# A change to a kernel

A Trainium2 kernel in raw Bass. Each change is traced through the code before it is run; then its result is given, and at the end why.

## The inputs

From the reference program:

~~~python
kernel_name = 'mk_hybrid_d2_jaxref_r8_12bae8'
~~~

The reference program's inputs, by name, type and shape:

~~~text
L0_attn_a_x: float32 [2, 512, 512]
L0_attn_a_w_q: float32 [512, 512]
L0_attn_a_w_k: float32 [512, 512]
L0_attn_a_w_v: float32 [512, 512]
L0_attn_a_w_o: float32 [512, 512]
L0_attn_b_W_in: float32 [2048, 512]
L0_attn_b_conv_w: float32 [1024, 4]
L0_attn_b_conv_b: float32 [1024]
L0_attn_b_W_x: float32 [64, 1024]
L0_attn_b_W_dt: float32 [1024, 32]
L0_attn_b_b_dt: float32 [1024]
L0_attn_b_A_log: float32 [1024, 16]
L0_attn_b_D: float32 [1024]
L0_attn_b_W_out: float32 [512, 1024]
L0_ffn_w_gate: float32 [1376, 512]
L0_ffn_b_gate: float32 [1376]
L0_ffn_w_up: float32 [1376, 512]
L0_ffn_b_up: float32 [1376]
L0_ffn_w_down: float32 [512, 1376]
L0_ffn_b_down: float32 [512]
L1_attn_a_wq: float32 [4096, 512]
L1_attn_a_wk: float32 [1024, 512]
L1_attn_a_wv: float32 [1024, 512]
L1_attn_a_wo: float32 [512, 4096]
L1_attn_b_w_gate: float32 [1376, 512]
L1_attn_b_w_up: float32 [1376, 512]
L1_attn_b_w_down: float32 [512, 1376]
L1_ffn_route_w: float32 [8, 512]
L1_ffn_A: float32 [8, 16, 512]
L1_ffn_Bw: float32 [8, 512, 16]
~~~

## The kernel

This version passes the check below. Parts that the changes do not touch are left out, as marked.

~~~python
from contextlib import ExitStack
import numpy as np
import concourse.bass as bass
from concourse import mybir
F32 = mybir.dt.float32
F32R = mybir.dt.float32r
I32 = mybir.dt.int32
BF16 = mybir.dt.bfloat16
ALU = mybir.AluOpType
ACT = mybir.ActivationFunctionType
AX = mybir.AxisListType
P = 128
B, L, H = 2, 512, 512
TT, HC = L // P, H // P
INTER = 1376
FK = -(-INTER // P)
D_IN, N_ST, R_DT, K_CONV = 1024, 16, 32, 4
DT = D_IN // P
A_HEADS, A_DK = 32, 16
# ... lines 20 to 23 left out
EW = E * R_LORA + E
A_QUADS = A_HEADS // 4
A_ROWS = 3 * A_DK
A_LAG = 6
A_SLOTS = 4
A_VW = 32
# ... lines 30 to 35 left out
HL = L // 2
QS = 8
NG = 4
# ... lines 39 to 45 stand in the diff
    names += [("gv", i) for i in range(2 * HC)] + [("gk", g) for g in range(G_KV)]
    names += [(w, h) for h in range(G_KV * G_REP) for w in ("gq", "go")]
    names += [(w, j, c) for j in range(len(TK_W)) for w in ("tg", "tu") for c in range(HC)]
    names += [("td", k) for k in range(FK)]
    return names
UNIT_AT = {n: i for i, n in enumerate(unit_names())}
def schedule():
    s = []
    def ffn(b):
        s = []
        for k in range(FK + 1):
            s += [("fproj", b, k), ("fmul", b, k)] if k < FK else []
            s += [("fdown", b, k - 1)] if k else []
        return s
    def scan(b):
        return [("scan", b, half, i, q) for half in range(2) for i in range(DT) for q in range(N_ST // QS)]
    def back(b):
        return [("mback", b, i) for i in range(DT + 1)]
    def front(b):
        return [("mproj", b), ("mssm", b), ("mturn", b)]
    def mix(a, c):
        out, done = [], 0
        for n, item in enumerate(a):
            out.append(item)
            want = (n + 1) * len(c) // len(a)
# ... lines 71 to 92 stand in the diff
        return [("fg", item[2]), ("fu", item[2])]
    if kind == "fdown":
        return [("fd", item[2])]
    if kind == "mproj":
        return [("mx", i) for i in range(DT)]
    if kind == "mback":
        i = item[2]
        return ([("mg", i)] if i < DT else []) + ([("mo", i - 1)] if i else [])
    if kind == "gqa":
        out = [("gv", i) for i in range(2 * HC)] + [("gk", 0), ("gq", 0), ("gq", 1)]
# ... lines 103 to 110 left out
    if kind == "topk":
        return [(w, j, c) for j in range(len(TK_W)) for w in ("tg", "tu") for c in range(HC)] + [("td", k) for k in range(FK)]
    return []
def scan_group(b, half, i, g):
    return ((2 * b + half) * DT + i) * (N_ST // NG) + g
def columns(widths):
    at, out = 0, {}
    for name, w in widths:
        out[name] = (at, at + w)
        at += w
    return out, at
# ... lines 122 to 128 stand in the diff
a_scores a_max a_max_split a_max_turned a_max_rows a_max_in_0 a_max_in_1 a_ones_in a_scores_T a_exp a_values a_quad_kept a_quad_turned a_normed o_turned o_hi o_lo a_out
f_gate f_up f_gated f_mul f_split f_acc
m_proj m_pad_zero m_pad m_conv m_silu m_ssm m_ssm_kept m_rms_in m_rms_sqrt m_rows m_turned m_rows_kept m_bc_out m_bc_in_0 m_bc_in_1
m_dt_pre m_dt_exp m_dt_ln m_dt_clip m_dt_sub m_dtx m_dA m_u m_h m_hc m_y m_y_kept
g_v g_v_kept g_k g_q g_swap g_cos g_rot g_roped g_q_high g_k_split g_q_split g_scores g_shift g_exp g_inv g_p g_turned g_pT_act g_pT_dve
# ... lines 134 to 136 left out
""".split()
def added_by_row(items):
    per = dict(attn_out=TT, gqa=TT * G_KV, lora=TT, topk=TT)
    total, done = 0, {}
    for it in items:
# ... lines 142 to 145 left out
        done[it[1]] = total if n else done.get(it[1], 0)
    return done
def hybrid_layers(nc, x_d, units_d, const_d, small_d, bdown_d, out_d):
    items = schedule()
    order = [u for it in items for u in item_units(it)]
    down_units = [u for u, name in enumerate(order) if name[0] in ("fd", "mo", "td")]
    row_done = added_by_row(items)
    first_unit, n = [], 0
    for it in items:
        first_unit.append(n)
        n += len(item_units(it))
    with ExitStack() as ctx:
        def sb(name, shape, dt=F32):
            return ctx.enter_context(nc.sbuf_tensor(name, shape, dt))
# ... lines 160 to 166 stand in the diff
        const = sb("const_sb", [P, CONST_W])
        small = sb("small_sb", [P, SMALL_W])
        bdown = sb("bdown", [P, H])
        ident_r = sb("ident_r", [P, P], F32R)
        mask_r = sb("mask_r", [P, P], F32R)
        ra_hi = sb("ra_hi", [P, HC * EW], F32R)
        ra_lo = sb("ra_lo", [P, HC * EW], F32R)
        negA = sb("negA", [P, DT * N_ST])
        eps = sb("eps", [P, 2])
        x = sb("x_sb", [P, B, TT, H])
        hT_hi = sb("hT_hi", [P, B, HC, L], F32R)
        hT_lo = sb("hT_lo", [P, B, HC, L], F32R)
# ... lines 179 to 183 left out
        sd = sb("sd", [P, TT])
# ... lines 185 to 191 left out
        def cut(stage, words, parts=1, dt=F32):
            at = cuts.get(stage, 0)
# ... lines 194 to 199 left out
        a_v = cut("a", TT * A_HEADS * A_VW, TT)
        a_q, a_k = cut("a", A_SLOTS * 1024, 2 * A_SLOTS, F32R), cut("a", A_SLOTS * 1024, 2 * A_SLOTS, F32R)
        a_hi, a_lo = a_q[:, 2 * A_SLOTS - 2:], a_k[:, 2 * A_SLOTS - 2:]
# ... lines 203 to 207 left out
        a_quad = cut("a", L)
# ... lines 209 to 223 left out
        g_v = cut("g", TT * 1024, TT)
# ... lines 225 to 247 left out
        l_whT = cut("l", L)
        l_eq, l_rank, l_hot = cut("l", TT * E, TT), cut("l", TT * E, TT), cut("l", TT * E, TT)
        l_max, l_first = cut("l", TT), cut("l", TT)
        ps = ctx.enter_context(nc.psum_tensor("ps", [P, 8, 512], F32))
        def col(name, lo=0, hi=None):
            a, b = (CONST if name in CONST else SMALL)[name]
            t = const if name in CONST else small
            return t[:, a + lo:(a + hi if hi is not None else b)]
# ... lines 256 to 262 stand in the diff
            def did(ins, sem=None):
                sem = step if sem is None else sem
                ins.then_inc(sem, 1)
                made[sem.name] = made.get(sem.name, 0) + 1
                eng.wait_ge(sem, made[sem.name])
            def go(ins, sem=None):
                sem = step if sem is None else sem
                ins.then_inc(sem, 1)
                made[sem.name] = made.get(sem.name, 0) + 1
            def own(sem, back):
                if made.get(sem.name, 0) > back:
                    eng.wait_ge(sem, made[sem.name] - back)
            def need(sem, k=1):
                seen[sem.name] = seen.get(sem.name, 0) + k
                eng.wait_ge(sem, seen[sem.name])
            def reuse(name, sem, depth=1, step=1):
                uses[name] = uses.get(name, 0) + 1
                if uses[name] > depth:
                    eng.wait_ge(sem, step * (uses[name] - depth))
# ... lines 282 to 287 left out
            return dict(did=did, go=go, own=own, need=need, reuse=reuse, f_reuse=f_reuse, skip_f=skip_f)
        block = ctx.enter_context(nc.Block())
# ... lines 290 to 296 stand in the diff
                while at["u"] < min(upto, len(order)):
                    u = at["u"]
                    if u >= RING_IN:
                        sp.wait_ge(s["unit_split"], u - RING_IN + 1)
                    sp.dma_start(w_in[:, u % RING_IN], units_d[UNIT_AT[order[u]]]).then_inc(unit_in[u % RING_IN], 16)
                    at["u"] += 1
            def load_bc(b, half, q):
                for r in (q * QS, q * QS + 4, N_ST + q * QS, N_ST + q * QS + 4):
                    sp.dma_start(m_bc[:, r:r + 4], bc_d[b, r:r + 4, half * HL:(half + 1) * HL].partition_broadcast(P))\
                        .then_inc(bc_in[q], 16)
            def load_quad(b, j):
                before = A_QUADS * b + j - A_SLOTS
# ... lines 309 to 345 stand in the diff
                        sp.dma_start(a_k[row:row + 2].bitcast(F32), a_quad[0:2].unsqueeze(1).broadcast_to([2, 2 * A_SLOTS, L]))\
                            .then_inc(s["a_ones_in"], 16)
                    for j in range(A_QUADS):
                        at_q = j % A_SLOTS * 2
                        c["need"](s["a_max_rows"])
                        for h in range(2):
                            row = h * 64 + A_ROWS
                            sp.dma_start(a_q[row:row + 2, at_q:at_q + 2].rearrange("p s t -> p (s t)").bitcast(F32),
                                         a_max_T[16 * h:16 * h + 16, j % 2]).then_inc(max_in[j % 2], 16)
                        if 1 <= j and j + A_SLOTS - 1 < A_QUADS:
                            load_quad(b, j + A_SLOTS - 1)
                elif it[0] == "mturn":
                    c["need"](s["m_rows_kept"])
                    sp.dma_start(bc_d[b], m_ssmT[R_DT:R_DT + 2 * N_ST, :]).then_inc(s["m_bc_out"], 16)
                    sp.wait_ge(s["m_bc_out"], 16 * (b + 1))
                    load_bc(b, 0, 0)
                    load_bc(b, 0, 1)
                elif it[0] == "scan" and it[2:] in ((0, DT - 1, 1), (1, 0, 0)):
                    load_units(first_unit[n] + RING_IN)
                    left = it[4] * QS // NG
                    sp.wait_ge(s["m_u"], (2 * b + 1) * DT * N_ST // NG - left)
                    sp.wait_ge(s["m_hc"], (2 * b + 1) * DT * N_ST // NG - left)
# ... lines 368 to 371 left out
            for b in range(B):
                sp.wait_ge(s["x_added"], row_done[b])
                sp.dma_start(out_d[b].rearrange("(t p) h -> p t h", p=P), x[:, b]).then_inc(s["x_out"], 16)
            sp.wait_ge(s["x_out"], 16 * B)
        @block.gpsimd
        def _(pool):
            c = counting(pool)
            need = c["need"]
            at, ropes = {"u": 0}, {"all": 0, "q": 0}
            pool.wait_ge(s["const_in"], 16)
# ... lines 382 to 388 left out
                    c["did"](nc.gpsimd.tensor_scalar(w_hi[:, r], raw, 1.0, 1.0, ALU.mult, ALU.mult), s["unit_hi"])
                    c["did"](nc.gpsimd.tensor_tensor(w_lo[:, r], raw, w_hi[:, r].bitcast(F32), ALU.subtract), s["unit_split"])
                    at["u"] += 1
            for n, it in enumerate(items):
# ... lines 393 to 396 left out
                        c["did"](nc.gpsimd.tensor_tensor(k_s[:, t], k_u[:, t], k_abs[:, t], ALU.mult), s["k_masked"])
                    split_units(first_unit[n] + len(item_units(it)))
                elif it[0] == "gqa":
                    names = item_units(it)
                    for k, name in enumerate(names):
# ... lines 402 to 406 left out
                        c["did"](nc.gpsimd.tensor_tensor(sw, sw, col("sin"), ALU.mult), s["g_rot"])
                        ropes["all"] += 1
                        if name[0] == "gq":
                            need(s["g_q_high"])
                            r = ropes["q"] % 2
                            c["did"](nc.gpsimd.tensor_tensor(g_q_lo[:, r], g_qk[:, r], g_q_hi[:, r].bitcast(F32), ALU.subtract), s["g_q_split"])
                            ropes["q"] += 1
                    split_units(first_unit[n] + len(names))
                else:
                    split_units(first_unit[n] + len(item_units(it)))
        @block.tensor
        def _(pe):
            c = counting(pe)
# ... lines 420 to 426 stand in the diff
                drains[sem.name] = drains.get(sem.name, 0) + 1
                drained[bank] = (sem, drains[sem.name])
                return ps[:, bank]
            def mm(out, lhsT, rhs, start, stop, sem=None):
                ins = T.matmul(out, lhsT, rhs, start=start, stop=stop)
                if sem is not None:
                    ins.then_inc(sem, 1)
                elif at["owed"]:
                    ins.then_inc(s["unit_used"], at["owed"])
                    at["owed"] = 0
            def mm3(out, lhi, llo, rhi, rlo, start, stop, sem=None):
                mm(out, llo, rhi, start, False)
                mm(out, lhi, rlo, False, False)
                mm(out, lhi, rhi, False, stop, sem)
            def turn(out, in_, sem=None):
                ins = T.transpose(out, in_, ident)
                if sem is not None:
                    ins.then_inc(sem, 1)
            def unit(name, ahead=0):
                u = at["u"] + ahead
                assert order[u] == name, (order[u], name)
                pe.wait_ge(s["unit_split"], u + 1)
                return w_hi[:, u % RING], w_lo[:, u % RING]
# ... lines 450 to 464 stand in the diff
                        k == 0, k == HC - 1, sem if k == HC - 1 else None)
            def turn_tiles(src, turned, drain):
                for k in range(HC):
# ... lines 468 to 483 stand in the diff
                if b == 0:
                    need(s["a_kept_ones"], 2 * TT)
                def maxima(k):
                    j, bank = k // TT - 1, 6 + (k // TT - 1) % 2
                    if k % TT == 0 and 0 <= j < A_QUADS:
                        need(s["a_max_split"])
                        turn(claim(bank, s["a_max_rows"])[0:32, 0:P], a_max_hl[:, j % 2].bitcast(F32), s["a_max_turned"])
                def scores(k, pair):
                    j, r = k // TT, k % TT
# ... lines 493 to 499 stand in the diff
                    for h in range(2):
                        rows_in = slice(64 * h, 64 * h + A_ROWS)
                        mm(ps[:, bank + h], a_q[rows_in, slot, r * P:(r + 1) * P], a_k[rows_in, slot], True, True, s["a_scores"] if h else None)
                def scores_T(k, pair):
                    j, r = k // TT, k % TT
                    if not 0 <= k < TT * A_QUADS:
                        return
                    if k == 0 and pair == 0:
                        at["ones"] += 32
                        pe.wait_ge(s["a_ones_in"], at["ones"])
                    if r == 0 and pair == 0:
                        at["maxima"][j % 2] += 32
                        pe.wait_ge(max_in[j % 2], at["maxima"][j % 2])
                    slot = j % A_SLOTS * 2 + pair
# ... lines 514 to 537 left out
            def attn_out(b):
# ... lines 539 to 554 left out
            def fproj(b, k):
                project(claim(4, s["f_gated"]), ("fg", k), b, s["f_gate"])
                project(claim(5, s["f_mul"]), ("fu", k), b, s["f_up"])
            def fdown(b, k):
                down(("fd", k), k, FK - 1, s["f_split"], s["f_acc"])
            def mproj(b):
                for i in range(DT):
# ... lines 562 to 567 stand in the diff
                        mm(ps[:, 6, t * 64:(t + 1) * 64], m_xs[:, i, t * P:(t + 1) * P], col("W_x", i * 64, (i + 1) * 64),
                           i == 0, i == DT - 1, s["m_ssm"] if (t, i) == (TT - 1, DT - 1) else None)
            def mturn(b):
                need(s["m_rows"])
                o = claim(7, s["m_rows_kept"])
# ... lines 573 to 576 left out
            def scan(b, half, i, q):
                def time_steps(i):
                    o = claim(6, s["m_dt_clip"])
                    for r in range(2):
                        mm(o[:, r * HL:(r + 1) * HL], col("W_dt", (i + r) * P, (i + r + 1) * P)[0:R_DT],
                           m_ssmT[0:R_DT, half * HL:(half + 1) * HL], True, True, s["m_dt_pre"] if r else None)
                if (half, i, q) == (0, 0, 0):
                    scan_first(b)
                if (i, q) == (0, 0):
                    time_steps(0)
                if q == 0:
                    if i % 2 and i + 1 < DT:
                        time_steps(i + 1)
                    claim(7, s["m_y_kept"])
                for g in range(q * QS // NG, (q + 1) * QS // NG):
                    need(s["m_hc"])
                    slot = scan_group(b, half, i, g) % G_RING * NG
                    for r in range(NG):
                        st = g * NG + r
                        mm(ps[:, 7, 0:HL], ident, m_st[:, slot + r, 1:SEG], st == 0, st == N_ST - 1, s["m_y"] if r == NG - 1 else None)
            def mback(b, i):
                if i < DT:
                    project(claim(4 + i % 2, s["f_gated"]), ("mg", i), b, s["f_gate"])
                    drains[s["f_mul"].name] += 1
# ... lines 601 to 609 stand in the diff
                    drains["g_swap"] += 1
                    drained[bank] = (s["g_swap"], drains["g_swap"])
                    return o
                project(claim_rope(3), ("gk", 0), b, s["g_k"])
                project(claim_rope(7), ("gq", 0), b, s["g_q"])
                project(claim_rope(7), ("gq", 1), b, s["g_q"])
                need(s["g_v_kept"], 2 * TT)
                def scores(h):
# ... lines 618 to 622 left out
                    for t in range(TT):
                        bank, at_s = g_bank[t]
# ... lines 625 to 678 left out
            def lora(b):
                for t in range(TT):
# ... lines 681 to 686 stand in the diff
                o = claim(6, s["l_kept"])
                for t in range(TT):
                    turn(o[:, t * P:(t + 1) * P], l_wh[:, t], s["l_turned"] if t == TT - 1 else None)
                need(s["l_kept"])
                for t in range(TT):
                    mm(claim(t, s["x_added"]), l_whT[:, t * P:(t + 1) * P], col("Bw"), True, True, s["l_out"])
            def topk(b):
# ... lines 694 to 700 stand in the diff
                    if k < FK:
                        kp = min(P, INTER - k * P)
                        o = claim(4 + k % 2, s["k_lo"])
                        for t in range(TT):
# ... lines 705 to 717 stand in the diff
        def _(act):
            c = counting(act, s["act_step"])
# ... lines 720 to 741 stand in the diff
                        need(s["a_max_turned"])
                        reuse(f"max_in{j % 2}", max_in[j % 2], 1, 2 * 16)
                        go(A(a_max_T[0:32, j % 2], ps[0:32, bank, 0:P], ACT.Copy), s["a_max_rows"])
                for k in range(TT * A_QUADS + A_LAG + 3):
                    kQ = k - A_LAG - 5
                    if kQ >= 0 and kQ % TT == 0:
                        quad = kQ // TT
                        act.wait_ge(s["a_values"], TT * (A_QUADS * b + quad + 1))
                        reuse("a_quad", s["a_quad_turned"])
                        go(A(a_quad, ps[:, 6 + quad % 2], ACT.Copy), s["a_quad_kept"])
# ... lines 752 to 761 left out
            def attn_out(b):
# ... lines 763 to 765 left out
            def fmul(b, k):
# ... lines 767 to 769 left out
            def mproj(b):
# ... lines 771 to 779 left out
            def mssm(b):
                need(s["m_rms_in"])
                did(A(m_rms, m_rms, ACT.Sqrt, bias=eps[:, 1:2]), s["m_rms_sqrt"])
            def mturn(b):
                need(s["m_turned"])
                did(A(m_ssmT[0:64, :], ps[0:64, 7], ACT.Copy), s["m_rows_kept"])
            def scan(b, half, i, q):
                def time_steps(i):
                    need(s["m_dt_pre"])
                    reuse("m_e", s["m_dt_sub"])
                    for r in range(2):
# ... lines 791 to 796 stand in the diff
                    need(s["m_dtx"])
                for g in range(q * QS // NG, (q + 1) * QS // NG):
                    n = scan_group(b, half, i, g)
                    if n >= 2:
                        act.wait_ge(s["m_h"], n - 1)
                    for r in range(NG):
                        st = i * N_ST + g * NG + r
                        go(A(m_dA[:, n % 2 * NG + r, 1:SEG], m_dt[:, i % 4], ACT.Exp, scale=negA[:, st:st + 1]), s["m_dA"])
                if q == 0 and i % 2 and i + 1 < DT:
                    time_steps(i + 1)
# ... lines 807 to 811 left out
            def gqa(b):
# ... lines 813 to 816 left out
                def swap(bank):
# ... lines 818 to 823 left out
                def exp(t):
                    bank, at_s = g_bank[t]
# ... lines 826 to 870 left out
            def lora(b):
                need(s["l_turned"])
                did(A(l_whT, ps[:, 6], ACT.Copy), s["l_kept"])
            def topk(b):
# ... lines 875 to 881 left out
                first = heads_done["counts"]
                def one_bit(counts, cands):
                    act.wait_ge(s["k_cand"], cands + 1)
                    for r in range(2):
                        A(k_sign[:, r * INTER:(r + 1) * INTER], k_abs[:, 2 + r], ACT.Sign, bias=k_cand.bitcast(F32)[:, 2 + r:3 + r], scale=-1.0,
                          accum_out=k_sum[:, r:r + 1]).then_inc(s["k_count"], 1)
                    act.wait_ge(s["k_count"], counts + 2)
                one_bit(first, first // 2)
                with act.Fori(0, 30 // BITS) as r:
                    for j in range(BITS):
                        one_bit(r * (2 * BITS) + (first + 2 + 2 * j), r * BITS + (first // 2 + 1 + j))
                heads_done["counts"] += 62
                for k in range(FK):
                    kp = min(P, INTER - k * P)
# ... lines 896 to 909 stand in the diff
                    stages[it[0]](*it[1:])
        @block.vector
        def _(dve):
# ... lines 913 to 928 stand in the diff
                    go(V.bn_aggr(mv[:, t], stat[:, t]))
                did(V.bn_aggr(mv[:, TT - 1], stat[:, TT - 1]), s["ln_stat"])
                need(s["ln_sqrt"])
# ... lines 932 to 950 stand in the diff
                did(V.reciprocal(a_inv.rearrange("p (t h) -> p t h", t=TT), o[:, :, :, A_DK]))
# ... lines 952 to 958 stand in the diff
                        norm(kN // TT)
                    j, r = k // TT, k % TT
                    if j < A_QUADS:
                        if r == 0:
                            own(s["a_max_split"], 1)
                        for pair in range(2):
                            need(s["a_scores"])
                            top = a_max[:, j % 2].rearrange("p (h c) -> p h c", h=2)[:, :, pair * TT + r]
                            go(V.reduce_max(top, ps[:, pair * 2:pair * 2 + 2], AX.X), s["a_max"])
# ... lines 968 to 974 left out
            def attn_out(b):
# ... lines 976 to 985 left out
            def fmul(b, k):
# ... lines 987 to 994 left out
            def fdown(b, k):
                if k == FK - 1:
                    add_accumulators(b, s["f_acc"])
            def mproj(b):
# ... lines 999 to 1009 left out
            def mssm(b):
# ... lines 1011 to 1023 left out
            def scan(b, half, i, q):
# ... lines 1025 to 1043 left out
                def inputs(half, i, g):
                    n = scan_group(b, half, i, g)
                    slot = n % G_RING * NG
                    if n >= G_RING:
                        dve.wait_ge(s["m_y"], n - G_RING + 1)
                    if i == 0:
                        dve.wait_ge(bc_in[g * NG // QS], 16 * 4 * (2 * b + half + 1))
                    if half:
                        at = i * N_ST + g * NG
# ... lines 1053 to 1055 left out
                def following(g):
                    at = (half * DT + i) * (N_ST // NG) + g + 1
# ... lines 1058 to 1065 left out
                for g in range(q * QS // NG, (q + 1) * QS // NG):
                    n = scan_group(b, half, i, g)
                    slot, dA = n % G_RING * NG, n % 2 * NG
# ... lines 1069 to 1085 left out
                    if half == 0:
                        at = i * N_ST + g * NG
                        did(V.tensor_copy(m_last[:, at:at + NG].unsqueeze(2), m_st[:, slot:slot + NG, HL:SEG]))
                    rows = m_st[:, slot:slot + NG, 1:SEG]
# ... lines 1090 to 1103 left out
            def gqa(b):
                def times_cos(out, bank, sem):
                    need(sem)
# ... lines 1107 to 1109 left out
                    did(V.tensor_tensor(out, part, g_sw[:, done["swap"] % 2], ALU.add), s["g_roped"])
# ... lines 1111 to 1123 left out
                def top(t, src=None):
                    bank, at_s = g_bank[t]
# ... lines 1126 to 1132 left out
                def keep_turned(t):
                    dve.wait_ge(s["g_turned"], done["g"] * TT + t + 1)
                    if done["g"]:
                        dve.wait_ge(s["g_values"], done["g"])
# ... lines 1137 to 1154 left out
                    did(V.tensor_tensor(g_s0, g_s0, col("mask"), ALU.add))
# ... lines 1156 to 1186 left out
            def lora(b):
# ... lines 1188 to 1203 left out
            def topk(b):
# ... lines 1205 to 1216 left out
                cands, steps, counts = done["cands"], done["bits"], 2 * done["cands"]
                def one_bit(j, cands, steps, counts):
                    V.tensor_scalar(k_cand, k_t, k_bit[:, j:j + 1], None, ALU.bitwise_or).then_inc(s["k_cand"], 1)
                    dve.wait_ge(s["k_cand"], cands + 1)
# ... lines 1221 to 1224 left out
                    V.tensor_scalar(k_ok[:, 0:2], k_cnt[:, 0:2], TOPK - 0.5, -1.0, ALU.is_lt, ALU.mult).then_inc(s["k_bits"], 1)
                    dve.wait_ge(s["k_count"], counts + 2)
                    V.tensor_scalar(k_ok[:, 2:4], k_sum, 2.0 * TOPK - INTER - 0.5, -1.0, ALU.is_lt, ALU.mult).then_inc(s["k_bits"], 1)
# ... lines 1228 to 1255 left out
                for t in range(TT):
                    th = thr[:, t:t + 1]
                    did(V.tensor_scalar(k_junk[:, 0], k_abs[:, t], th, None, ALU.is_lt, ALU.add, accum_out=k_cnt[:, t:t + 1]))
                    did(V.tensor_scalar(k_drop[:, t:t + 1], k_cnt[:, t:t + 1], -1.0, TOPK + 0.5, ALU.mult, ALU.add))
                    did(V.tensor_scalar(k_eq, k_abs[:, t], th, None, ALU.is_equal))
                    did(V.tensor_tensor_scan(k_s[:, t], k_eq, k_eq, 0.0, ALU.add, ALU.max))
                    did(V.scalar_tensor_tensor(k_eq, k_s[:, t], k_drop[:, t:t + 1], k_eq, ALU.is_gt, ALU.mult))
                    did(V.scalar_tensor_tensor(k_abs[:, t], k_abs[:, t], th, k_eq, ALU.is_gt, ALU.add), s["k_mask"])
                for k in range(FK):
                    kp = min(P, INTER - k * P)
                    need(s["k_hi"])
# ... lines 1267 to 1288 stand in the diff
    def out_tile(m, rows):
        part = np.zeros((P, H), np.float32)
        part[:rows.shape[0]] = rows
# ... lines 1292 to 1296 left out
    kind, k = name[0], name[1]
    r = slice(k * P, (k + 1) * P)
    if kind in ("aq", "ak", "fg", "fu", "mx", "gq", "gk"):
        src = w[dict(aq="L0_attn_a_w_q", ak="L0_attn_a_w_k", fg="L0_ffn_w_gate", fu="L0_ffn_w_up", mx="L0_attn_b_W_in",
# ... lines 1301 to 1304 left out
    if kind in ("av", "ao", "fd", "mo", "go", "td"):
        src = w[dict(av="L0_attn_a_w_v", ao="L0_attn_a_w_o", fd="L0_ffn_w_down", mo="L0_attn_b_W_out", go="L1_attn_a_wo",
# ... lines 1307 to 1311 left out
    src = w["L1_attn_b_w_gate" if kind == "tg" else "L1_attn_b_w_up"]
# ... lines 1313 to 1344 left out
    put("A_log", by_tile(w["L0_attn_b_A_log"], DT))
# ... lines 1346 to 1348 left out
    put("route_A", by_tile(ra.T, HC))
# ... lines 1350 to 1368 left out
~~~

## The check

Each version is built for the chip and then run in the instruction-level simulator with its race detector on. The run must end, and the outputs must be finite and agree with the reference within bounds. A version can fail by a data race, a semaphore race, a deadlock, NaN or inf, wrong values, a read of memory that it has not written, or a refusal by the build. The simulator fills memory that was never written with NaN and refuses most reads of bytes that still belong to an earlier tile.

## Change 1, to the kernel above

~~~diff
--- before.py
+++ after.py
@@ -39,7 +39,7 @@
 SEG = HL + 1
 G_RING = 3
 def unit_names():
-    names = [("aq", m) for m in range(HC)] + [("ak", m) for m in range(HC)]
+    names = [(w, m) for m in range(HC) for w in ("aq", "ak")]
     names += [("av", c) for c in range(HC)] + [("ao", c) for c in range(HC)]
     names += [(w, k) for k in range(FK) for w in ("fg", "fu", "fd")]
     names += [(w, i) for i in range(DT) for w in ("mx", "mg", "mo")]
@@ -71,22 +71,26 @@
             out += c[done:want]
             done = want
         return out
-    s += [("ln", 0), ("attn_qkv", 0), ("ln", 1), ("attn_heads", 0), ("attn_out", 0)]
-    s += [("attn_qkv", 1), ("ln", 0), ("attn_heads", 1), ("attn_out", 1)]
-    s += ffn(0)[:1] + [("ln", 1)] + ffn(0)[1:]
-    s += ffn(1)[:1] + [("ln", 0)] + ffn(1)[1:2] + front(0) + mix(scan(0), ffn(1)[2:])
-    s += back(0)[:1] + [("ln", 1)] + back(0)[1:]
-    s += front(1) + [("ln", 0)] + mix(scan(1), ffn(0))
-    s += back(1)[:1] + [("ln", 0)] + back(1)[1:]
-    s += [("ln", 1)] + ffn(1) + [("ln", 1)]
+    def ln(b):
+        return [("ln_rows", b), ("ln_turn", b)]
+    s += ln(0) + [("attn_qk", 0), ("ln_rows", 1), ("attn_v", 0), ("ln_turn", 1), ("attn_heads", 0)]
+    s += [("attn_qk", 1), ("attn_out", 0), ("ln_rows", 0), ("attn_v", 1), ("ln_turn", 0), ("attn_heads", 1)]
+    s += ffn(0)[:2] + [("attn_out", 1), ("ln_rows", 1)] + ffn(0)[2:4] + [("ln_turn", 1)] + ffn(0)[4:]
+    s += ffn(1)[:1] + ln(0) + ffn(1)[1:2] + front(0) + mix(scan(0), ffn(1)[2:])
+    s += back(0)[:1] + ln(1) + back(0)[1:]
+    s += front(1) + ln(0) + mix(scan(1), ffn(0))
+    s += back(1)[:1] + ln(0) + back(1)[1:]
+    s += ln(1) + ffn(1) + ln(1)
     s += [("gqa", 0), ("gqa", 1)]
-    both = [("ln", 0), ("ln", 1)], [("lora", 0), ("lora", 1)]
-    s += both[0] + both[1] + both[0] + [("topk", 0), ("topk", 1)] + both[0] + both[1]
+    both, lora = ln(0) + ln(1), [("lora", 0), ("lora", 1)]
+    s += both + lora + both + [("topk", 0), ("topk", 1)] + both + lora
     return s
 def item_units(item):
     kind = item[0]
-    if kind == "attn_qkv":
-        return [("aq", m) for m in range(HC)] + [("ak", m) for m in range(HC)] + [("av", c) for c in range(HC)]
+    if kind == "attn_qk":
+        return [(w, m) for m in range(HC) for w in ("aq", "ak")]
+    if kind == "attn_v":
+        return [("av", c) for c in range(HC)]
     if kind == "attn_out":
         return [("ao", c) for c in range(HC)]
     if kind == "fproj":
@@ -122,7 +126,7 @@
 CONST, CONST_W = columns([("ident", P), ("mask", P), ("key_scale", P), ("cos", L), ("sin", L), ("rev", E)])
 SMALL, SMALL_W = columns([("b_gate", FK), ("b_up", FK), ("conv_w", DT * K_CONV), ("conv_b", DT), ("b_dt", DT), ("D", DT),
                           ("A_log", DT * N_ST), ("W_x", DT * 64), ("W_dt", D_IN), ("route_A", HC * (E * R_LORA + E)), ("Bw", H)])
-SEMS = """const_in small_in bdown_in x_in_0 x_in_1 x_out unit_in_0 unit_in_1 unit_in_2 unit_in_3
+SEMS = """const_in small_in bdown_in x_in_0 x_in_1 x_in_2 x_in_3 x_other x_out unit_in_0 unit_in_1 unit_in_2 unit_in_3
 unit_hi unit_split unit_used consts_ready eps_set negA_exp dve_step act_step x_added
 ln_stat ln_sqrt ln_rows ln_turned ln_hi ln_lo
 a_proj a_hi a_lo a_stack_out_0 a_stack_out_1 a_stack_in_0 a_stack_in_1 a_stack_in_2 a_stack_in_3 a_v a_v_kept a_ones a_kept_ones
@@ -160,7 +164,7 @@
         s = {n: ctx.enter_context(nc.semaphore(n)) for n in SEMS}
         unit_in = [s["unit_in_0"], s["unit_in_1"], s["unit_in_2"], s["unit_in_3"]]
         stack_in = [s["a_stack_in_0"], s["a_stack_in_1"], s["a_stack_in_2"], s["a_stack_in_3"]]
-        x_in = [s["x_in_0"], s["x_in_1"]]
+        x_in = [s["x_in_0"], s["x_in_1"], s["x_in_2"], s["x_in_3"]]
         bc_in = [s["m_bc_in_0"], s["m_bc_in_1"]]
         max_in = [s["a_max_in_0"], s["a_max_in_1"]]
         stack_out = [s["a_stack_out_0"], s["a_stack_out_1"]]
@@ -256,7 +260,7 @@
         def across(ap, n):
             return ap.unsqueeze(ap.ndim).broadcast_to(list(ap.shape) + [n])
         ident = col("ident")
-        stack_d = nc.dram_tensor("stack_scratch", (B, 2, 3, A_HEADS, A_DK, L), F32, kind="Internal").ap()
+        stack_d = nc.dram_tensor("stack_scratch", (B, 2, A_HEADS, 3, A_DK, L), F32, kind="Internal").ap()
         bc_d = nc.dram_tensor("bc_scratch", (B, 2 * N_ST, L), F32, kind="Internal").ap()
         def counting(eng, step=None):
             made, seen, uses = {}, {}, {}
@@ -290,7 +294,8 @@
         @block.sync
         def _(sp):
             c = counting(sp)
-            sp.dma_start(x[:, 0], x_d[0].rearrange("(t p) h -> p t h", p=P)).then_inc(x_in[0], 16)
+            for t in range(TT):
+                sp.dma_start(x[:, 0, t], x_d[0, t * P:(t + 1) * P]).then_inc(x_in[t], 16)
             sp.dma_start(const[:, :], const_d).then_inc(s["const_in"], 16)
             at = {"u": 0, "bc": 0}
             def load_units(upto):
@@ -309,37 +314,38 @@
                 if before >= 0:
                     sp.wait_ge(s["a_scores_T"], 16 * (before + 1))
                 for qk, dst in ((0, a_q), (1, a_k)):
-                    for h in range(4):
-                        row = h % 2 * 64
-                        sp.dma_start(dst[row:row + A_ROWS, j % A_SLOTS * 2 + h // 2].bitcast(F32), stack_d[b, qk, :, 4 * j + h])\
+                    for h in range(2):
+                        row, at_q = h * 64, j % A_SLOTS * 2
+                        sp.dma_start(dst[row:row + A_ROWS, at_q:at_q + 2].bitcast(F32),
+                                     stack_d[b, qk, 4 * j:4 * j + 4].rearrange("(s h) c r t -> h (c r) s t", h=2)[h])\
                             .then_inc(stack_in[j % A_SLOTS], 16)
             load_units(RING_IN)
-            sp.dma_start(x[:, 1], x_d[1].rearrange("(t p) h -> p t h", p=P)).then_inc(x_in[1], 16)
+            sp.dma_start(x[:, 1], x_d[1].rearrange("(t p) h -> p t h", p=P)).then_inc(s["x_other"], 16)
             sp.dma_start(small[:, :], small_d).then_inc(s["small_in"], 16)
             sp.dma_start(bdown[:, :], bdown_d.partition_broadcast(P)).then_inc(s["bdown_in"], 16)
             for n, it in enumerate(items):
                 nxt = first_unit[n] + len(item_units(it))
                 b = it[1]
-                if it[0] == "attn_qkv":
-                    load_units(first_unit[n] + 2 * HC)
-                    for qk in range(2):
-                        for m in range(HC):
-                            if qk:
-                                load_units(first_unit[n] + 2 * HC + m + 1)
+                if it[0] == "attn_qk":
+                    load_units(nxt)
+                    for m in range(HC):
+                        if m == HC - 2:
+                            load_units(nxt + HC)
+                        for qk in range(2):
                             for part, sem, src in ((0, s["a_hi"], a_hi), (1, s["a_lo"], a_lo)):
                                 c["need"](sem)
                                 for slot in (((0, 1), (2,)), ((0, 2), (1,)))[qk][part]:
-                                    sp.dma_start(stack_d[b, qk, slot, 8 * m:8 * m + 8].rearrange("h r t -> (h r) t"), src[:, m % 2].bitcast(F32))\
-                                        .then_inc(stack_out[m % 2], 16)
-                            if qk and m == 1:
-                                sp.wait_ge(stack_out[0], 16 * (3 * HC * b + 9))
-                                load_quad(b, 0)
-                                load_quad(b, 1)
+                                    sp.dma_start(stack_d[b, qk, 8 * m:8 * m + 8, slot].rearrange("h r t -> h r t"), src[:, qk].bitcast(F32))\
+                                        .then_inc(stack_out[qk], 16)
+                        if m == 1:
+                            for r in range(2):
+                                sp.wait_ge(stack_out[r], 16 * 3 * (HC * b + 1))
+                            load_quad(b, 0)
+                            load_quad(b, 1)
                     for r in range(2):
                         sp.wait_ge(stack_out[r], 16 * 3 * HC * (b + 1))
                     load_quad(b, 2)
                     load_quad(b, 3)
-                    load_units(nxt)
                 elif it[0] == "attn_heads":
                     c["need"](s["a_ones"])
                     for row in (A_ROWS, 64 + A_ROWS):
@@ -420,7 +426,7 @@
             need = c["need"]
             T = nc.tensor
             drains, drained = {}, {}
-            at = {"u": 0, "owed": 0, "stacks": [0] * A_SLOTS, "maxima": [0, 0], "ones": 0}
+            at = {"u": 0, "owed": 0, "turned": 0, "stacks": [0] * A_SLOTS, "maxima": [0, 0], "ones": 0}
             def claim(bank, sem):
                 if bank in drained:
                     pe.wait_ge(*drained[bank])
@@ -450,15 +456,23 @@
             def release(k=1):
                 at["u"] += k
                 at["owed"] += k
+            fresh = {b: [] for b in range(B)}
+            def rows_kept(b, k):
+                if fresh[b]:
+                    assert len(fresh[b]) == HC - k
+                    pe.wait_ge(s["ln_lo"], fresh[b].pop(0))
             def project(bank_ap, name, b, sem):
                 hi, lo = unit(name)
                 for k in range(HC):
+                    rows_kept(b, k)
                     w = slice(k * P, (k + 1) * P)
                     mm3(bank_ap, hi[:, w], lo[:, w], hT_hi[:, b, k], hT_lo[:, b, k], k == 0, k == HC - 1,
                         sem if k == HC - 1 else None)
                 release()
-            def rows(bank_ap, names, src_hi, src_lo, t, width, sem):
+            def rows(bank_ap, names, src_hi, src_lo, t, width, sem, b=None):
                 for k in range(HC):
+                    if b is not None:
+                        rows_kept(b, k)
                     hi, lo = unit(names[k], k)
                     w = slice(t * P, (t + 1) * P)
                     mm3(bank_ap[:, 0:width], src_hi[:, k, w], src_lo[:, k, w], hi[:, 0:width], lo[:, 0:width],
@@ -468,16 +482,19 @@
                     o = claim(k, drain)
                     for t in range(TT):
                         turn(o[:, t * P:(t + 1) * P], src[:, t, k * P:(k + 1) * P], turned if t == TT - 1 else None)
-            def ln(b):
+            def ln_turn(b):
                 need(s["ln_rows"], TT)
                 turn_tiles(xn, s["ln_turned"], s["ln_lo"])
-                need(s["ln_lo"], HC)
-            def attn_qkv(b):
-                for w in ("aq", "ak"):
-                    for m in range(HC):
-                        project(claim(4 + m % 2, s["a_lo"]), (w, m), b, s["a_proj"])
-                for t in range(TT):
-                    rows(claim(t, s["a_v_kept"]), [("av", k) for k in range(HC)], hT_hi[:, b], hT_lo[:, b], t, H, s["a_v"])
+                assert not fresh[b]
+                fresh[b] += [HC * at["turned"] + k + 1 for k in range(HC)]
+                at["turned"] += 1
+            def attn_qk(b):
+                for m in range(HC):
+                    for qk, w in enumerate(("aq", "ak")):
+                        project(claim(4 + qk, s["a_lo"]), (w, m), b, s["a_proj"])
+            def attn_v(b):
+                for t in range(TT):
+                    rows(claim(t, s["a_v_kept"]), [("av", k) for k in range(HC)], hT_hi[:, b], hT_lo[:, b], t, H, s["a_v"], b)
                 release(HC)
                 need(s["a_v_kept"], TT)
             def attn_heads(b):
@@ -493,7 +510,7 @@
                     if j >= A_QUADS:
                         return
                     if r == 0 and pair == 0:
-                        at["stacks"][j % A_SLOTS] += 8 * 16
+                        at["stacks"][j % A_SLOTS] += 4 * 16
                         pe.wait_ge(stack_in[j % A_SLOTS], at["stacks"][j % A_SLOTS])
                     slot, bank = j % A_SLOTS * 2 + pair, pair * 2
                     claim(bank, s["a_max"])
@@ -562,6 +579,8 @@
                     project(claim(4 + i % 2, s["m_pad"]), ("mx", i), b, s["m_proj"])
             def mssm(b):
                 need(s["m_silu"], DT)
+                if b == 0:
+                    pe.wait_ge(s["small_in"], 16)
                 claim(6, s["m_ssm_kept"])
                 for t in range(TT):
                     for i in range(DT):
@@ -601,9 +620,11 @@
                 if i:
                     down(("mo", i - 1), i - 1, DT - 1, s["f_split"], s["f_acc"])
             def gqa(b):
+                if b == 0:
+                    pe.wait_ge(s["consts_ready"], 2)
                 for half in range(2):
                     for t in range(TT):
-                        rows(claim(t, s["g_v_kept"]), [("gv", half * HC + k) for k in range(HC)], hT_hi[:, b], hT_lo[:, b], t, 512, s["g_v"])
+                        rows(claim(t, s["g_v_kept"]), [("gv", half * HC + k) for k in range(HC)], hT_hi[:, b], hT_lo[:, b], t, 512, s["g_v"], b)
                     release(HC)
                 def claim_rope(bank):
                     o = claim(bank, s["g_swap"])
@@ -681,6 +702,7 @@
                     o = claim(4 + t // 2, s["l_read"]) if t % 2 == 0 else ps[:, 4 + t // 2]
                     a, w = t % 2 * EW, slice(t * P, (t + 1) * P)
                     for k in range(HC):
+                        rows_kept(b, k)
                         mm3(o[:, a:a + EW], hT_hi[:, b, k, w], hT_lo[:, b, k, w], ra_hi[:, k * EW:(k + 1) * EW],
                             ra_lo[:, k * EW:(k + 1) * EW], k == 0, k == HC - 1, s["l_h"] if k == HC - 1 and t % 2 else None)
                 need(s["l_wh"])
@@ -694,7 +716,7 @@
                 for j, w in enumerate(TK_W):
                     for kind, sem, drain, bank in (("tg", s["k_gate"], s["k_silu"], 0), ("tu", s["k_up"], s["k_up_kept"], 4)):
                         for t in range(TT):
-                            rows(claim(bank + t, drain), [(kind, j, k) for k in range(HC)], hT_hi[:, b], hT_lo[:, b], t, w, sem)
+                            rows(claim(bank + t, drain), [(kind, j, k) for k in range(HC)], hT_hi[:, b], hT_lo[:, b], t, w, sem, b)
                         release(HC)
                 need(s["k_masked"], TT)
                 for k in range(FK + 1):
@@ -705,13 +727,10 @@
                             turn(o[0:kp, t * P:(t + 1) * P], k_s[:, t, k * P:k * P + kp], s["k_turned"] if t == TT - 1 else None)
                     if k:
                         down(("td", k - 1), k - 1, FK - 1, s["k_lo"], s["k_acc"], min(P, INTER - (k - 1) * P))
-            stages = dict(ln=ln, attn_qkv=attn_qkv, attn_heads=attn_heads, attn_out=attn_out, fproj=fproj, fdown=fdown, mproj=mproj, mssm=mssm, mturn=mturn,
+            stages = dict(ln_turn=ln_turn, attn_qk=attn_qk, attn_v=attn_v, attn_heads=attn_heads, attn_out=attn_out, fproj=fproj, fdown=fdown, mproj=mproj, mssm=mssm, mturn=mturn,
                           scan=scan, mback=mback, gqa=gqa, lora=lora, topk=topk)
             pe.wait_ge(s["const_in"], 16)
             for n, it in enumerate(items):
-                if n == 1:
-                    pe.wait_ge(s["small_in"], 16)
-                    pe.wait_ge(s["consts_ready"], 1)
                 if it[0] in stages:
                     stages[it[0]](*it[1:])
         @block.scalar
@@ -720,22 +739,28 @@
             did, go, need, reuse = c["did"], c["go"], c["need"], c["reuse"]
             A = nc.scalar.activation
             heads_done = {"g": 0, "swap": 0, "counts": 0}
-            def ln(b):
+            def ln_rows(b):
                 need(s["ln_stat"])
                 did(A(sd[:, :], mv[:, :, 1], ACT.Sqrt, bias=eps[:, 0:1]), s["ln_sqrt"])
+            def ln_turn(b):
                 for k in range(HC):
                     need(s["ln_turned"])
-                    did(A(hT_hi[:, b, k], ps[:, k], ACT.Copy), s["ln_hi"])
-            def attn_qkv(b):
-                for m in range(2 * HC):
-                    need(s["a_proj"])
-                    reuse(f"a_hi{m % 2}", stack_out[m % 2], 1, 3 * 16)
-                    did(A(a_hi[:, m % 2], ps[:, 4 + m % 2], ACT.Copy), s["a_hi"])
+                    go(A(hT_hi[:, b, k], ps[:, k], ACT.Copy), s["ln_hi"])
+            def attn_qk(b):
+                for m in range(HC):
+                    for qk in range(2):
+                        need(s["a_proj"])
+                        reuse(f"a_hi{qk}", stack_out[qk], 1, 3 * 16)
+                        go(A(a_hi[:, qk], ps[:, 4 + qk], ACT.Copy), s["a_hi"])
+            def attn_v(b):
                 for t in range(TT):
                     need(s["a_v"])
                     did(A(a_v[:, t].rearrange("p (h d) -> p h d", h=A_HEADS)[:, :, 0:A_DK], ps[:, t].rearrange("p (h d) -> p h d", h=A_HEADS), ACT.Copy),
                         s["a_v_kept"])
             def attn_heads(b):
+                if b == 0:
+                    act.wait_ge(s["small_in"], 16)
+                    go(A(negA[:, :], col("A_log"), ACT.Exp), s["negA_exp"])
                 def maxima(k):
                     j, bank = k // TT - 1, 6 + (k // TT - 1) % 2
                     if k % TT == 0 and 0 <= j < A_QUADS:
@@ -791,6 +816,8 @@
                         did(A(m_e[:, r], ps[:, 6, r * HL:(r + 1) * HL], ACT.Abs, bias=col("b_dt", i + r, i + r + 1)))
                     did(A(m_e, m_e, ACT.Exp, scale=-1.0), s["m_dt_exp"])
                     did(A(m_l, m_e, ACT.Ln, bias=1.0), s["m_dt_ln"])
+                if (b, half, i, q) == (0, 0, 0, 0):
+                    act.wait_ge(s["consts_ready"], 2)
                 if (i, q) == (0, 0):
                     time_steps(0)
                 if q == 0 and i % 2 == 0:
@@ -896,14 +923,11 @@
                     need(s["k_turned"])
                     c["f_reuse"]()
                     did(A(f_hi[0:kp, k % 2], ps[0:kp, 4 + k % 2], ACT.Copy), s["k_hi"])
-            stages = dict(ln=ln, attn_qkv=attn_qkv, attn_heads=attn_heads, attn_out=attn_out, fmul=fmul, mproj=mproj, mssm=mssm, mturn=mturn,
+            stages = dict(ln_rows=ln_rows, ln_turn=ln_turn, attn_qk=attn_qk, attn_v=attn_v, attn_heads=attn_heads, attn_out=attn_out, fmul=fmul, mproj=mproj, mssm=mssm, mturn=mturn,
                           scan=scan, mback=mback, gqa=gqa, lora=lora, topk=topk)
             act.wait_ge(s["eps_set"], 2)
+            did(A(sd[:, 0:2], eps[:, :], ACT.Sqrt))
             for n, it in enumerate(items):
-                if n == 1:
-                    act.wait_ge(s["small_in"], 16)
-                    did(A(negA[:, :], col("A_log"), ACT.Exp), s["negA_exp"])
-                    act.wait_ge(s["consts_ready"], 1)
                 if it[0] == "fmul" or it[0] == "mback" and it[2] < DT:
                     c["skip_f"]()
                 if it[0] in stages:
@@ -913,16 +937,22 @@
             c = counting(dve, s["dve_step"])
             did, go, need, reuse = c["did"], c["go"], c["need"], c["reuse"]
             V = nc.vector
-            done = {"g": 0, "bits": 0, "cands": 0, "swap": 0}
+            done = {"g": 0, "rows": 0, "bits": 0, "cands": 0, "swap": 0}
             own, held = c["own"], []
             def split(hi, lo, src, sem):
                 did(V.tensor_copy(hi, src))
                 did(V.tensor_tensor(lo, src, hi.bitcast(F32), ALU.subtract), sem)
             def add_rows(b, t, bank):
                 go(V.tensor_tensor(x[:, b, t], x[:, b, t], ps[:, bank], ALU.add), s["x_added"])
-            def ln(b):
+            def ln_rows(b):
+                first = done["rows"] == 0
+                done["rows"] += 1
+                if done["rows"] == 2:
+                    dve.wait_ge(s["x_other"], 16)
                 own(s["x_added"], 0)
                 for t in range(TT):
+                    if first:
+                        dve.wait_ge(x_in[t], 16)
                     go(V.bn_stats(stat[:, t], x[:, b, t]))
                 own(s["dve_step"], 0)
                 for t in range(TT - 1):
@@ -932,19 +962,30 @@
                 did(V.reciprocal(sd[:, :], sd[:, :]))
                 for t in range(TT):
                     go(V.tensor_scalar(xn[:, t], x[:, b, t], mv[:, t, 0:1], sd[:, t:t + 1], ALU.subtract, ALU.mult), s["ln_rows"])
+            def ln_turn(b):
                 for k in range(HC):
                     need(s["ln_hi"])
                     go(V.tensor_tensor(hT_lo[:, b, k], ps[:, k], hT_hi[:, b, k].bitcast(F32), ALU.subtract), s["ln_lo"])
-            def attn_qkv(b):
+            def attn_qk(b):
+                go(V.memset(a_quad, 1.0), s["a_ones"])
                 if b == 0:
-                    heads = a_v.rearrange("p t (h d) -> p t h d", h=A_HEADS)
-                    for t in range(TT):
-                        go(V.memset(heads[:, t, :, A_DK:A_DK + 1], 1.0), s["a_kept_ones"])
-                        go(V.memset(heads[:, t, :, A_DK + 1:A_VW], 0.0), s["a_kept_ones"])
-                for m in range(2 * HC):
-                    need(s["a_hi"])
-                    reuse(f"a_lo{m % 2}", stack_out[m % 2], 1, 3 * 16)
-                    did(V.tensor_tensor(a_lo[:, m % 2], ps[:, 4 + m % 2], a_hi[:, m % 2].bitcast(F32), ALU.subtract), s["a_lo"])
+                    dve.wait_ge(s["const_in"], 16)
+                    dve.wait_ge(s["small_in"], 16)
+                    dve.wait_ge(s["bdown_in"], 16)
+                for m in range(HC):
+                    if b == 0:
+                        heads = a_v[:, m].rearrange("p (h d) -> p h d", h=A_HEADS)
+                        go(V.memset(heads[:, :, A_DK:A_DK + 1], 1.0), s["a_kept_ones"])
+                        go(V.memset(heads[:, :, A_DK + 1:A_VW], 0.0), s["a_kept_ones"])
+                    for qk in range(2):
+                        need(s["a_hi"])
+                        reuse(f"a_lo{qk}", stack_out[qk], 1, 3 * 16)
+                        go(V.tensor_tensor(a_lo[:, qk], ps[:, 4 + qk], a_hi[:, qk].bitcast(F32), ALU.subtract), s["a_lo"])
+                    if b == 0 and m == 0:
+                        go(V.tensor_copy(ident_r[:, :], ident))
+                        go(V.tensor_copy(mask_r[:, :], col("mask")))
+                    if b == 0 and m == 1:
+                        split(ra_hi[:, :], ra_lo[:, :], col("route_A"), s["consts_ready"])
             def norm(quad):
                 need(s["a_quad_turned"])
                 o = ps[:, 6 + quad % 2].rearrange("p (t h d) -> p t h d", t=TT, h=4)
@@ -952,7 +993,9 @@
                 did(V.tensor_tensor(a_o[:, :, 64 * quad:64 * quad + 64].rearrange("p t (h d) -> p t h d", h=4), o[:, :, :, 0:A_DK],
                                     across(a_inv.rearrange("p (t h) -> p t h", t=TT), A_DK), ALU.mult), s["a_normed"])
             def attn_heads(b):
-                go(V.memset(a_quad, 1.0), s["a_ones"])
+                if b == 0:
+                    dve.wait_ge(s["negA_exp"], 1)
+                    did(V.tensor_scalar(negA[:, :], negA[:, :], -1.0, None, ALU.mult), s["consts_ready"])
                 for k in range(TT * A_QUADS + A_LAG + 3):
                     kN = k - A_LAG - 6
                     if kN >= 0 and kN % TT == 0:
@@ -1267,22 +1310,11 @@
                     c["f_reuse"]()
                     go(V.tensor_tensor(f_lo[0:kp, k % 2], ps[0:kp, 4 + k % 2], f_hi[0:kp, k % 2].bitcast(F32), ALU.subtract), s["k_lo"])
                 add_accumulators(b, s["k_acc"])
-            stages = dict(ln=ln, attn_qkv=attn_qkv, attn_heads=attn_heads, attn_out=attn_out, fmul=fmul, fdown=fdown, mproj=mproj, mssm=mssm,
+            stages = dict(ln_rows=ln_rows, ln_turn=ln_turn, attn_qk=attn_qk, attn_heads=attn_heads, attn_out=attn_out, fmul=fmul, fdown=fdown, mproj=mproj, mssm=mssm,
                           scan=scan, mback=mback, gqa=gqa, lora=lora, topk=topk)
             did(V.memset(eps[:, 0:1], LN_EPS), s["eps_set"])
             did(V.memset(eps[:, 1:2], RMS_EPS), s["eps_set"])
-            dve.wait_ge(x_in[0], 16)
-            for n, it in enumerate(items):
-                if n == 1:
-                    dve.wait_ge(s["const_in"], 16)
-                    dve.wait_ge(s["small_in"], 16)
-                    dve.wait_ge(s["bdown_in"], 16)
-                    dve.wait_ge(x_in[1], 16)
-                    did(V.tensor_copy(ident_r[:, :], ident))
-                    did(V.tensor_copy(mask_r[:, :], col("mask")))
-                    split(ra_hi[:, :], ra_lo[:, :], col("route_A"), None)
-                    dve.wait_ge(s["negA_exp"], 1)
-                    did(V.tensor_scalar(negA[:, :], negA[:, :], -1.0, None, ALU.mult), s["consts_ready"])
+            for it in items:
                 if it[0] in stages:
                     stages[it[0]](*it[1:])
 def unit_block(name, w):
~~~

### Trace

1. Hunks in order.
- `unit_names` interleaves aq/ak names, which changes `UNIT_AT`.
- `schedule` splits `ln` into `ln_rows`/`ln_turn` and `attn_qkv` into `attn_qk`/`attn_v`, and moves `attn_out`.
- `item_units` follows the split.
- SEMS gains x_in_2, x_in_3 and x_other.
- `stack_d` becomes (B,2,heads,3,dk,L).
- sync: x loads per tile, `load_quad` with 2 DMAs per operand, and a new attn_qk branch.
- PE: `fresh`/`rows_kept`, `ln_turn`, attn_qk, attn_v, 4*16 stack counts, moved waits for small_in and consts_ready.
- ACT: ln split, `go` in place of `did`, negA exp moved, a warm-up Sqrt into `sd`.
- DVE: ln split, per-tile x waits, constants moved into attn_qk, negA negation moved to attn_heads.

2. Unit order. `UNIT_AT` and `unit_names` change together, and `order` comes from `item_units`. attn_qk gives aq0, ak0, aq1, and PE's `for m ... for qk, w` calls `project` in that order, so `unit()`'s assert holds. attn_v takes av0..av3 and then `release(HC)`. The schedule now puts attn_out(0) after attn_qk(1), and `order` follows the items on every engine. The host packing of the units is left out, but it is presumably indexed by name.

3. x loads. x_in[t] receives 16 each. The first `ln_rows` waits `x_in[t]` before each bn_stats. The second is `("ln_rows",1)`, where done["rows"]==2 waits x_other. Row 1 is read nowhere earlier. Closed.

4. Stack DRAM layout. The store is `stack_d[b, qk, 8m:8m+8, slot]`, an [8,16,512] region with head stride 3·16·512, from `src[:, qk]` [128,512]. Element counts match and order is (h r) t on both sides. The source has dim 0 = 128 partitions. The destination's slowest dim is 8, so k is at most 8 engines, yet the semaphore still gains 16.
The load is `stack_d[b,qk,4j:4j+4].rearrange("(s h) c r t -> h (c r) s t")[h]`. Here (c r) is mergeable because c's stride is 16·512, giving [48,2,512]. Head is 4j+2s+h, in slot pair s, row h*64. The old code put head h at row h%2*64 and slot h//2, the same mapping. The destination is [48,2,512]. Closed.

5. Stack counts. Each load_quad now issues 2 operands × 2 = 4 DMAs, and PE expects 4*16. Closed. `stack_out[qk]` per item: 4 m × 3 DMAs = 12×16, because qk has slots 2+1 for the hi and lo parts. Waiting after m==1 for 16·3·(HC·b+1) means, for b=0, 48 on each semaphore, which is one m's worth: m=0, heads 0-7, so quads 0 and 1.
Can the m=1 DMAs' increments fill that 48? The ACT reuse `reuse(f"a_hi{qk}", stack_out[qk], 1, 3*16)` makes the m=1 write of a_hi wait 48. SP issues the m=1 stores only after need(a_hi) for m=1. Those come after that wait, so all m=0 stores have landed first. The m=1 lo store follows as well. Hence no mixing for the value 48: it is reached before any m=1 increment starts. Closed.

6. a_hi/a_lo alias. `a_hi = a_q[:, 2*A_SLOTS-2:]` is slots 6 and 7, meaning quad slot 3. load_quad(0) and (1) write slots 0..3, and the loads of 2 and 3 come after the full stack_out waits, so slot 3 is overwritten only after the stores finish. Closed for b=0.
For b=1, attn_qk(1) writes a_hi, slot 3 of a_q, after attn_heads(0). PE's projections of qk(1) come after heads(0) in PE order, and PE completes in order. The a_lo region in a_k slot 3 is read by the same matmuls. ACT's a_hi write needs a_proj, incremented by a later matmul. Closed. load_quad(b=1,0) waits a_scores_T for `before`=8·1+0−4=4. Closed.

7. The wait counter in `reuse`: ACT uses a_hi0 count 2 → 48. At b=1, m=0 it is count 5 → 192 = 12·16. DVE a_lo has the same form. When ACT writes a_hi at m, the store of a_lo m−1 is covered too, since 48 counts hi and lo. Does DVE's earlier read of a_hi m−1 precede it? The a_lo store follows DVE's a_lo, so yes.

8. PE banks in attn_qk: `claim(4+qk, a_lo)`. `drains` counts per semaphore: claims alternate 4,5, so the first has drains 1, the second 2, and reuse of bank 4 waits a_lo≥1. DVE emits a_lo in order qk=0, qk=1. Closed. Interleaving with other banks: ln_turn uses 0-3, and attn_v uses 0-3 with `a_v_kept`.
In order: ln_turn(0), attn_qk(0), attn_v(0), ln_turn(1). PE's claims of 0-3 by attn_v wait ln_lo counts: bank t waits ln_lo ≥ t+1. ln_turn(1) claims wait a_v_kept. Closed.

9. hT readiness. `rows_kept(b,k)` pops HC·turned+k+1. The first project after ln_turn reads all k, so it pops all four; later ones find the list empty. Consumers after each ln_turn(b): qk(b), fproj through `project`, mproj, gqa `rows`, lora, topk. `fresh` is per b. ln_turn(1) is followed by attn_heads(0), then attn_qk(1): pops. ln_turn(0) before attn_heads(1): next ffn(0) pops. In `both + lora`, ln_turn(0), ln_turn(1), then lora(0): pops fresh[0]. The final `ln(1)` before gqa: gqa(0) uses b=0, whose fresh came from back(1)'s `ln(0)`; gqa(0) pops it via rows.
Does any second ln_turn(b) hit `assert not fresh[b]`? ffn(1)[:1], ln(0), ..., front(0) pops in mproj. back(0)[:1]+ln(1)+back(0)[1:]+front(1): mproj(1) pops. front(1)+ln(0)+mix(scan(1),ffn(0)): pops in fproj. back(1)[:1]+ln(0)+back(1)[1:]+ln(1)+ffn(1): fproj pops fresh[1], then ln(1), gqa. But what of back(b) `mg` reads: mback(0, ...) uses hT[0], while ln(1) alters hT[1]. back(1)[:1], ln(0), back(1)[1:] reads b=1. All fine.

10. WAR on hT. ln_turn(0) in `attn_qk 1, attn_out 0, ln_rows 0, attn_v 1, ln_turn 0`: old readers of hT[0] were qk(0) and v(0), earlier on PE. ACT's hi write needs ln_turned from a later PE transpose, closed. hT_lo is written after ln_hi. Closed.

11. xn WAR. DVE ln_rows(1) writes `xn` while ln_turn(0)'s transposes read it. Formerly each ln contained need(ln_hi) on DVE. Now DVE order is ln_rows(0), ln_turn(0), attn_qk(0), ln_rows(1); DVE's ln_turn(0) needs all HC ln_hi, which follow the transposes. In every use, ln_turn follows its rows before the next ln_rows: rows 1, turn 1; rows 0, turn 0; rows 1 (after attn_out(1)), turn 1. Closed. `sd` is written by ACT Sqrt in ln_rows after ln_stat, and DVE's earlier sd reads are go's on ln_rows.

12. Is the ACT sd write of the next ln_rows ordered behind DVE's xn writes that read sd? Its `need(s["ln_stat"])` is incremented by DVE's bn_aggr, which follows `own(dve_step,0)`. The ln_rows increments are seen through PE: ACT needed ln_turned, which PE emits after `need(ln_rows, TT)`. Closed. mv and stat likewise: the previous xn ops finished before ln_hi, which DVE awaited.

13. Dropped `did`→`go`. ACT's ln_hi and a_hi have consumers on semaphores. PE reads hT_hi after ln_lo, where DVE had awaited ln_hi: transitive. SP needs a_hi directly. ACT's own later reads of hT_hi: none. In ln_turn, the banks are distinct. DVE's a_lo via go: readers are SP need(a_lo) and PE drains.

14. The x_added path. `own(s["x_added"],0)` in ln_rows waits all adds. DVE order for attn_out(1) then ln_rows(1) is right. fmul(0,0) precedes attn_out(1) on DVE, and PE runs fproj(0,0), then attn_out(1). attn_out's banks and f_hi/f_lo use are in left-out lines. ACT `skip_f` is run for fmul; attn_out may use f buffers or o_hi/o_lo (semaphores "o_hi o_lo" suggest its own). Does the cut memory of stage "a" overlap "f"? `cut(stage,...)` shares an arena by stage, as for "a" and "g". The diff places ffn(0)[:2] = fproj, fmul before attn_out(1), which reads o arrays. The scan already overlaps ffn with "m" in the passing code, so f buffers lie outside the shared arena at least there. Whether o_hi sits there against f is unprinted.

15. attn_out(0) after attn_qk(1), with attn_v(1) after. attn_out reads a_o; attn_qk(1) writes a_hi/a_lo in slot 3 of a_q/a_k and, through SP, load_quad into a_q/a_k slots. Could the o buffers alias a_q/a_k? Lines 203 to 207 and the 539-554 attn_out are left out. If oT were cut from a_q slots, loading quads 0 and 1 would clobber it; the diff does not show this, so no verdict rests on it. attn_qk's DVE memset of `a_quad` is the next printed alias candidate.

16. `go(V.memset(a_quad, 1.0), s["a_ones"])` moved to the start of attn_qk. At b=1 the previous readers of a_quad are heads(0)'s last transposes (a_quad_turned), which DVE's norm needed. So the memset is ordered after. SP then reads a_quad for the ones rows in attn_heads after need(a_ones). ACT writes a_quad in heads after a_values, whose matmuls follow PE's wait on a_ones_in. Closed. Does attn_out use a_quad? Not printed.

17. Semaphore count: `a_kept_ones`, 2 per m, 4 m = 8 = 2*TT. a_v's ACT writes cols 0..15 and the memsets 16..31, disjoint. Constants: ident_r/mask_r are copied with go, unawaited; then `split` at m=1 starts with did(tensor_copy) on dve_step, whose wait counts all made on dve_step, covering both copies. Then consts_ready=1; negA negation makes 2. mask_r or ident_r readers on PE: the wait on consts_ready≥1 has been removed from PE's n==1.

18. Who reads ident_r/mask_r on PE? Their lines sit in left-out text, and the printed waits are at gqa (2). If attn_heads adds the mask, it needs an order: PE's attn_heads waits a_lo claims? The last DVE a_lo (m=3) is made after consts_ready on DVE and split's dids were awaited by DVE. PE reaches heads only after stacks loaded, whose stores needed every a_lo, and stack_in waits on PE. So it is transitively ordered even there. Closed.

19. const_in: PE waits const_in before items. DVE waits it in attn_qk b=0 before use. key_scale, used by gqa, is after. GpSimd waits const_in itself. ACT bias reads: b_dt, b_gate after small_in in attn_heads(0); ACT reads const after that? Row 1's swap and cos are later. PE's `W_x` read waits small_in in mssm. PE `Bw` and `W_dt` come after. ra_hi in lora after gqa's wait. Closed. ACT negA: Exp after small_in; DVE waits negA_exp≥1, negates; ACT waits 2 in scan (0,0,0,0). `go` ACT negA has no self-read before.

20. Deadlock check: DVE in attn_heads waits negA_exp, which ACT issues at the start of its attn_heads, after attn_v(0), ln_turn(1). ACT's ln_turn(1) needs PE's ln_turn(1), which needs DVE ln_rows(1), before heads on DVE. Closed. DVE ln_rows(1) needs ln_sqrt; ACT order: attn_qk(0), ln_rows(1), attn_v(0). Same on both. PE attn_v(0) needs a_v_kept after ACT's ln_rows. Fine.
SP: load_units(nxt) in attn_qk at n waits unit_split − RING_IN, produced by GpSimd after PE's unit_used. first_unit+8 units: unit u waits unit_split ≥ u−3. SP must deliver stores before a_hi can be reused. PE's project(aq1) needs a_lo≥1, which needs no SP store for m=0. project m=1 on bank 4 waits a_lo 1. ACT a_hi m=1 waits stack_out 48, which needs SP stores of m=0. SP blocks in `load_units(nxt)` for unit 7, needing unit_split≥4, that is 4 units split; RING (left out) must be at least 4 or PE must use some. PE can run aq0, ak0 and, after a_lo 1, aq1 and ak1 without any store. Thus four units are used freely. Closed. At m==2, load_units(nxt+4): unit 11 needs unit_split≥8; splitting unit 7 needs PE to have used unit 7−RING. PE has stores of m≤1 issued, so it can reach m=2's and m=3's matmuls: a_lo for m=1 done; bank 4 claim at m=2 needs a_lo 3; m=3 needs a_lo of m=2, whose a_hi needs stack_out 96, stores of m=1, issued. Closed. nxt+HC for b=1 reaches attn_out's units, and later units wait likewise; the former RING bounds hold.

21. The warm-up `did(A(sd[:,0:2], eps[:,:], Sqrt))` runs after eps_set 2, on the act step; sd is [P,4], fine. The later ln Sqrt overwrites it, and ACT awaited the first.

22. Weighing: the riskiest access is the early slot 0/1 quad load at m==1, closed by the 48-count on both `stack_out` semaphores behind `reuse`. For b=1 the wait is 16·3·5=240 on each, reached only by m=0's stores for the same reason. The unprinted o buffers in step 15 leave some doubt, with a race as the alternative. No printed line fails, so the forecast is a pass.

Verdict before the run: it passes the check (chance of passing: 70 in 100).

### Result

The version failed with a data race.

~~~text
PsumBankConflict: PSUM bank conflict (core 0): PE WRITE(ps) and the earlier Activation READ(ps) both use PSUM bank 1, partitions 0-31, and nothing orders them: the earlier instruction is Activation instruction #21 and engine PE is only synchronized with Activation instructions through #20.
Prior Instruction I-16950 : ACT Activation wait:S[ln_turned]>=6 out=[dt.float32r@hT_hi_set+2560:[[4096, 128], [1, 512]]] in=[dt.float32@ps_set+512:[[4096, 128], [1, 512]], 0, 1, 0] func=ActivationFunctionType.Copy  update:S[ln_hi]++1
Current Instruction I-4608 :  PE Matmult out=[dt.float32@ps_set+512:[[4096, 128], [1, 512]]] in=[dt.float32r@a_8192_52_set+262144:[[4096, 48], [1, 512]], dt.float32r@a_4096_51_set+262144:[[4096, 48], [1, 128]]] start_tensor_calc=True stop_tensor_calc=True tile_size=(64, 128) tile_position=(64, 0)  update:S[a_scores]++1
~~~

## Trying a fix

PE's score matmul writes bank 1 in `attn_heads(0)` while ACT's `ln_hi` copy, the one waiting `ln_turned` >= 6, may still read it. That copy belongs to the second `ln_turn`, tile 1. PE is synchronized only through ACT #20; the read is #21. `scores` calls `claim(bank, s["a_max"])` for banks 0 and 2 only, yet writes `bank + h`: the bank 0 claim waits `ln_lo` 5, bank 1 needs 6; the bank 2 claim waits 7, bank 3 needs 8. The old `need(s["ln_lo"], HC)` covered all four; the change moved that wait to the next reader of the same row, which follows the heads. PE must await every `ln_lo` before scoring. A second `claim` would miscount `a_max`, so one wait at the head of `attn_heads` serves both rows and banks 1 and 3.

~~~diff
--- before.py
+++ after.py
@@ -501,4 +501,5 @@
                 if b == 0:
                     need(s["a_kept_ones"], 2 * TT)
+                pe.wait_ge(s["ln_lo"], HC * at["turned"])
                 def maxima(k):
                     j, bank = k // TT - 1, 6 + (k // TT - 1) % 2
~~~

`at["turned"]` is 2 and then 3 at the two calls, so PE waits for `ln_lo` 8 and 12, each behind the matching ACT reads. ACT and DVE both finish `ln_turn` before their `attn_heads`, so no cycle arises, and the later `rows_kept` waits are already met. The remaining risk is a second fault in left-out lines, likely around the moved `attn_out` and its buffers, which this stop hid. Chance of passing: 77 in 100.

The patched version passed the check.

The run confirms that waiting for every `ln_lo` closes the fault; it was not on a chip. The patch adds more order than needed: "PE must await every `ln_lo` before scoring" is too strong, because pair 0 needs banks 0 and 1 alone, yet its first matmul now waits for banks 2 and 3 too. That overlap at the head of `attn_heads` is given up; the deferred waits of other readers stay.

## Why change 1 failed

A quadrant of a PSUM bank that another engine still reads may be written only after a wait that covers that engine's last read there, whether or not the writer uses the data. The rule is the Trainium skill's PSUM page, which asks for guarding by bank and quadrant.

Before the change, PE's `ln` ended in a wait for all four banks, so an unclaimed bank was safe. On a chip, accesses that overlap in time raise an error, and colliding reads mostly return wrong data; PE may also overwrite tiles not yet read.

The trace in hindsight. Step 8 went wrong. It followed banks 0 to 3 through `attn_v` and `ln_turn(1)`, stopped there, and said "Closed". The next PE user of those banks is `scores` in `attn_heads(0)`; no step set its `claim` beside its `mm`. Step 9 tested only hT readers, though the removed `need(s["ln_lo"], HC)` also guarded PSUM banks.

Step 18 was too strong in its reason. Quad 0 is loaded in the `if m == 1` branch, so the first stack wait in `scores` covers the a_lo of m = 0 and 1, not "every a_lo". Its order still holds: PE's claim of bank 4 at m = 3 waits for an a_lo of m = 2, which DVE makes after the constants. Steps 5 and 7 recount correctly. Step 22's "No printed line fails" was false, since both lines of `scores` are printed.

To carry over. When a change removes a blanket wait on an engine, list every later instruction it covered, PSUM writes as well as data reads, and check that each bank written, not only the bank claimed, is covered by a wait.
